# A change to a kernel

A Trainium2 kernel in Tile for eight cores. Each change is traced through the code before it is run; then its result is given, and at the end why.

## The inputs

From the reference program:

~~~python
kernel_name = 'mk_decoder_postln_d1_seqx_r8_f05ee3'
~~~

The reference program's inputs, by name, type and shape, before any split over the cores:

~~~text
x: bfloat16 [8, 128, 256]
ctx_2048: bfloat16 [8, 128, 256]
L0_attn_ln_g: bfloat16 [256]
L0_attn_ln_b: bfloat16 [256]
L0_attn_Wq: bfloat16 [256, 256]
L0_attn_bq: bfloat16 [256]
L0_attn_Wk: bfloat16 [256, 256]
L0_attn_bk: bfloat16 [256]
L0_attn_Wv: bfloat16 [256, 256]
L0_attn_bv: bfloat16 [256]
L0_attn_Wo: bfloat16 [256, 256]
L0_attn_bo: bfloat16 [256]
L0_xattn_ssm_kernel: bfloat16 [16, 256]
L0_xattn_D: bfloat16 [16]
L0_ffn_W_q: bfloat16 [256, 128]
L0_ffn_keys: bfloat16 [2, 64, 64]
L0_ffn_down_embed: bfloat16 [512, 256]
L0_ffn_up_embed: bfloat16 [512, 256]
L0_ffn_gate_w: bfloat16 [256, 1024]
L0_ffn_up_w: bfloat16 [256, 1024]
L0_ffn_down_w: bfloat16 [1024, 256]
~~~

## The kernel

This version passes the check below.

~~~python
import concourse.bass as bass
from concourse import mybir
from concourse.replica_groups import get_dma_mask_from_physical, logical_to_physical_core_id
BF = mybir.dt.bfloat16
F32 = mybir.dt.float32
ALU = mybir.AluOpType
ACT = mybir.ActivationFunctionType
AX = mybir.AxisListType
POOL = mybir.EngineType.Pool
SP = mybir.EngineType.SP
EPS = 1e-5
NEG = -1e30
BIG = 3e38
GROUP = [list(range(8))]
EIGHT = ("core_a", "core_b", "hbm")
LN_EXP = "natural_log_exp_and_others"
SILU = "silu_and_others"
def input_shard_spec():
    return {
        "x": (EIGHT, None, None),
        "ctx_2048": (EIGHT, None, None),
        "L0_ffn_keys": ("core_a", None, None),
    }
def _bits(mask):
    return bin(mask).count("1")
def _phys(base, rank):
    return logical_to_physical_core_id(base + rank)
def kernel(tc, ins, outs):
    nc = tc.nc
    out = outs[0]
    ins = {k: v[:] for k, v in ins.items()}
    with (
        tc.sbuf_pool(name="sb", bufs=1) as sb,
        tc.tile_pool(name="dr", bufs=1, space=bass.MemoryType.DRAM) as dr,
        tc.psum_pool(name="ps", bufs=1) as ps,
    ):
        rcv = sb.tile([128, 2, 72], F32, name="rcv")
        gat = [sb.tile([128, 4, 256], BF, name="gat%d" % k) for k in range(2)]
        with tc.collective(replica_groups=GROUP, shared_outs=[rcv[:], gat[0][:], gat[1][:]], sems=3) as cc:
            with tc.manual_schedule():
                _body(tc, nc, ins, out, sb, dr, ps, rcv, gat, cc)
def _body(tc, nc, ins, out, sb, dr, ps, rcv, gat, cc):
    V, A, P, T, S = nc.vector, nc.scalar, nc.gpsimd, nc.tensor, nc.sync
    def bank(k, shape=(128, 512), dt=F32, name=None):
        return ps.tile(list(shape), dt, tag="b%d" % k, bufs=1, name=name)
    def mm(o, l, r, start, stop):
        T.matmul(o, lhsT=l, rhs=r, start=start, stop=stop, skip_group_check=True)
    def new(shape, dt, name):
        return sb.tile(list(shape), dt, name=name)
    def row(ap):
        return ap.rearrange("(o d) -> o d", o=1)
    A.preload_act_table_set(LN_EXP)
    x = new([128, 256], BF, "x")
    S.dma_start(out=x[:], in_=ins["x"][0])
    ctx = new([128, 256], BF, "ctx")
    S.dma_start(out=ctx[:], in_=ins["ctx_2048"][0])
    kpad = new([16, 384], BF, "kpad")
    V.memset(kpad[:], 0.0)
    S.dma_start(out=kpad[:, 128:384], in_=ins["L0_xattn_ssm_kernel"])
    cols = new([128, 4, 2], BF, "cols")
    def column(eng, k, key):
        with nc.allow_non_contiguous_dma(reason="tiny vectors"):
            eng.dma_start(out=cols[:, k], in_=ins["L0_attn_" + key].rearrange("(c p) -> p c", p=128))
    def weight(name, n, key):
        t = new([128, 2, n], BF, name)
        S.dma_start(out=t[:], in_=ins[key].rearrange("(c p) n -> p c n", p=128))
        return t
    def rows(name, n, key):
        t = new([128, n, 256], BF, name)
        S.dma_start(out=t[:], in_=ins[key].rearrange("(c p) n -> p c n", p=128))
        return t
    column(S, 0, "ln_g")
    column(S, 1, "ln_b")
    wq = weight("wq", 256, "L0_attn_Wq")
    wk = weight("wk", 256, "L0_attn_Wk")
    wv = weight("wv", 256, "L0_attn_Wv")
    vec = new([1, 2, 256], BF, "vec")
    S.dma_start(out=vec[:, 0], in_=row(ins["L0_attn_bv"]))
    S.dma_start(out=vec[:, 1], in_=row(ins["L0_attn_bo"]))
    wr = weight("wr", 128, "L0_ffn_W_q")
    de = rows("de", 4, "L0_ffn_down_embed")
    kdram = dr.tile([16, 384], BF, name="kdram")
    toep = [new([128, 8, 256], BF, "toep%d" % g) for g in range(2)]
    kd = kdram[:]
    def toeplitz(g):
        S.dma_start(
            out=toep[g][:],
            in_=bass.AP(tensor=kd.tensor, offset=kd.offset + 1 + g * 8 * 384, ap=[[1, 128], [384, 8], [1, 256]]),
        )
    ident = new([128, 128], BF, "ident")
    V.memset(ident[:], 1.0)
    cmq = new([128, 128], BF, "cmq")
    V.memset(cmq[:], 0.0)
    warm = new([128, 512], BF, "warm")
    V.memset(warm[:], 0.0)
    cmk = new([128, 128], BF, "cmk")
    V.memset(cmk[:], BIG)
    ones = new([1, 128], BF, "ones")
    V.memset(ones[:], 1.0)
    eps_t = new([128, 1], F32, "eps_t")
    V.memset(eps_t[:], EPS)
    vaug = new([128, 16, 17], BF, "vaug")
    V.memset(vaug[:], 1.0)
    nmx = new([128, 4, 32], BF, "nmx")
    V.memset(nmx[:], 0.0)
    rmat = new([128, 128], BF, "rmat")
    V.memset(rmat[:], 0.0)
    keyz = new([128, 2, 64], BF, "keyz")
    V.memset(keyz[:], 0.0)
    P.affine_select(out=ident[:], in_=ident[:], pattern=[[-1, 128]], compare_op=ALU.is_equal, fill=0.0, base=0, channel_multiplier=1)
    P.affine_select(out=cmq[:], in_=cmq[:], pattern=[[-1, 128]], compare_op=ALU.is_ge, fill=NEG, base=0, channel_multiplier=1)
    dvec = new([16, 1], BF, "dvec")
    P.dma_start(out=dvec[:], in_=ins["L0_xattn_D"].rearrange("(p o) -> p o", o=1))
    column(P, 2, "bq")
    column(P, 3, "bk")
    perm = new([128, 128], BF, "perm")
    P.tensor_copy(perm.rearrange("p (i h) -> p i h", h=16), ident.rearrange("p (h i) -> p i h", i=8))
    P.affine_select(out=cmk[:], in_=cmk[:], pattern=[[1, 128]], compare_op=ALU.is_ge, fill=0.0, base=0, channel_multiplier=-1)
    P.tensor_tensor(kpad[:, 128:129], kpad[:, 128:129], dvec[:], ALU.add)
    P.dma_start(out=kdram[:], in_=kpad[:])
    pm = new([128, 2], F32, "pm")
    V.tensor_reduce(out=pm[:], in_=ident.rearrange("p (i a d) -> p a i d", i=4, a=2), axis=AX.XY, op=ALU.max)
    def ln_scale(st, n):
        mv = new([128, 2], F32, "mv" + n)
        V.bn_aggr(out=mv[:], in_=st)
        lg = new([128, 1], F32, "lg" + n)
        A.activation(out=lg[:], in_=mv[:, 1:2], func=ACT.Ln, bias=eps_t[:], scale=1.0)
        rs = new([128, 1], F32, "rs" + n)
        A.activation(out=rs[:], in_=lg[:], func=ACT.Exp, scale=-0.5)
        return mv, rs
    def sub_mean(dst, src, mv):
        V.tensor_scalar(out=dst, in0=src, scalar1=mv[:, 0:1], scalar2=None, op0=ALU.subtract)
    def times(eng, dst, src, s):
        eng.tensor_scalar(out=dst, in0=src, scalar1=s, scalar2=None, op0=ALU.mult)
    def causal_bias(t):
        mm(t[:], ident[:], cmq[:].rearrange("p (o k) -> p o k", o=1).broadcast_to([128, 4, 128]), True, False)
    def keep_warm(t, n):
        mm(t, warm[:, 0:128], warm[:, 0:n], False, False)
    warm_ps = bank(5, name="warm_ps")
    for k in range(2):
        mm(warm_ps[:], warm[:, 0:128], warm[:], True, True)
    st0 = new([128, 6], F32, "st0")
    V.bn_stats(out=st0[:], in_=x[:])
    mv0, rs0 = ln_scale(st0[:], "0")
    xc = new([128, 256], BF, "xc")
    sub_mean(xc[:], x[:], mv0)
    ctxr = new([128, 2, 128], BF, "ctxr")
    cx = ctx[:]
    V.tensor_copy(ctxr[:], bass.AP(tensor=cx.tensor, offset=cx.offset + 127, ap=[list(cx.ap[0]), [128, 2], [-1, 128]]))
    dg0 = new([128, 128], BF, "dg0")
    times(V, dg0[:], ident[:], rs0[:])
    s_t = [bank(i, name="s%d" % i) for i in range(4)]
    for i in range(4):
        causal_bias(s_t[i])
    xt_ps = [bank(k, (128, 128), name="xt_ps%d" % k) for k in (4, 6)]
    for c in range(2):
        mm(xt_ps[c][:], xc[:, c * 128:(c + 1) * 128], dg0[:], True, True)
    kc_ps = bank(7, (128, 2, 128), name="kc_ps")
    for m in range(2):
        mm(kc_ps[:, m], ctxr[:, m], perm[:], m == 0, m == 1)
    keep_warm(s_t[3][:, 0:256], 256)
    colf = new([128, 4, 2], F32, "colf")
    V.tensor_copy(colf[:, 0:2], cols[:, 0:2])
    xt = new([128, 2, 128], BF, "xt")
    V.tensor_scalar(out=xt[:, 0], in0=xt_ps[0][:], scalar1=colf[:, 0, 0:1], scalar2=colf[:, 1, 0:1], op0=ALU.mult, op1=ALU.add)
    A.activation(out=xt[:, 1], in_=xt_ps[1][:], func=ACT.Identity, scale=colf[:, 0, 1:2], bias=colf[:, 1, 1:2])
    kct = new([128, 2, 8, 16], BF, "kct")
    A.copy(kct[:], kc_ps.rearrange("p m (i h) -> p m i h", h=16))
    bqm = new([128, 2, 2], F32, "bqm")
    V.tensor_tensor(
        bqm[:],
        cols[:, 2:3].broadcast_to([128, 2, 2]),
        pm[:].rearrange("p (a o) -> p a o", o=1).broadcast_to([128, 2, 2]),
        ALU.mult,
    )
    toeplitz(0)
    toeplitz(1)
    for hf in range(2):
        S.dma_start(out=keyz[hf * 64:(hf + 1) * 64, hf], in_=ins["L0_ffn_keys"][0])
    wo = new([128, 2, 256], BF, "wo")
    for c in range(2):
        for i2 in range(2):
            S.dma_start(
                out=wo[i2 * 64:(i2 + 1) * 64, c],
                in_=ins["L0_attn_Wo"].rearrange("(b i r) n -> i b r n", i=4, r=32)[2 * c + i2],
            )
    wu = weight("wu", 1024, "L0_ffn_up_w")
    wg = weight("wg", 1024, "L0_ffn_gate_w")
    wd = rows("wd", 8, "L0_ffn_down_w")
    ue = rows("ue", 4, "L0_ffn_up_embed")
    q_ps = [bank(k, (128, 128), name="q_ps%d" % k) for k in (5, 6)]
    k_ps = [bank(k, (128, 128), name="k_ps%d" % k) for k in (4, 7)]
    for w, t in ((wq, q_ps), (wk, k_ps)):
        for b in range(2):
            for c in range(2):
                mm(t[b][:], w[:, c, b * 128:(b + 1) * 128], xt[:, c], c == 0, c == 1)
    qm = new([128, 2, 2, 128], BF, "qm")
    kt = new([128, 2, 128], BF, "kt")
    keep_warm(s_t[0][:], 512)
    def mask_queries(par):
        A.activation(out=qm[:, par, 0], in_=q_ps[0][:], func=ACT.Identity, scale=pm[:, par:par + 1], bias=bqm[:, par, 0:1])
        V.tensor_scalar(out=qm[:, par, 1], in0=q_ps[1][:], scalar1=pm[:, par:par + 1], scalar2=bqm[:, par, 1:2], op0=ALU.mult, op1=ALU.add)
    mask_queries(0)
    V.tensor_copy(colf[:, 3:4], cols[:, 3:4])
    mask_queries(1)
    A.activation(out=kt[:, 0], in_=k_ps[0][:], func=ACT.Identity, bias=colf[:, 3, 0:1])
    V.tensor_scalar(out=kt[:, 1], in0=k_ps[1][:], scalar1=colf[:, 3, 1:2], scalar2=None, op0=ALU.add)
    pick = new([128, 4, 128], BF, "pick")
    sel4 = new([128, 4], F32, "sel4")
    def rg(i):
        return slice(32 * i, 32 * i + 32)
    v_ps = bank(5, (128, 256), name="v_ps")
    for c in range(2):
        mm(v_ps[:], xt[:, c], wv[:, c], c == 0, False)
    for b in range(2):
        for par in range(2):
            for i in range(4):
                j = 2 * b + par
                mm(s_t[i][:, j * 128:(j + 1) * 128], qm[rg(i), par, b], kt[rg(i), b], False, j == 3)
    mm(v_ps[:], ones[:], vec[:, 0], False, True)
    A.copy(vaug[:, :, 0:16], v_ps.rearrange("p (h d) -> p h d", d=16))
    st_t = {i: bank(4 + i, name="st%d" % i) for i in range(4)}
    def scores_t(order):
        for b in range(2):
            for i in order:
                mm(st_t[i][:, b * 256:(b + 1) * 256], kt[rg(i), b], qm[rg(i), :, b], b == 0, False)
    scores_t((0, 2, 3))
    scores_t((1,))
    V.tensor_reduce(out=sel4[:], in_=ident.rearrange("p (i r) -> p r i", i=4)[:, 0:4, :], axis=AX.X, op=ALU.max)
    V.tensor_copy(pick[:], sel4[:].rearrange("p (j o) -> p j o", o=1).broadcast_to([128, 4, 128]))
    pt = new([128, 4, 4, 128], BF, "pt")
    nmt = new([128, 128], BF, "nmt")
    def row_max(i):
        V.tensor_reduce(out=nmx[:, i, 0:4], in_=s_t[i].rearrange("p (j k) -> p j k", j=4), axis=AX.X, op=ALU.max, negate=True)
    nm_ps = {}
    def max_t(i):
        nm_ps[i] = bank(i, (128, 128), name="nm%d" % i)
        mm(nm_ps[i][rg(i)], nmx[:, i], ident[:], True, True)
    def max_evac(eng, i):
        eng(nmt[rg(i)], nm_ps[i][rg(i)])
    def sub_max(i):
        for j in range(4):
            mm(st_t[i][:, j * 128:(j + 1) * 128], pick[rg(i), j], nmt[rg(i)], False, j == 3)
    def expo(i):
        A.activation(out=pt[:, i].rearrange("p j q -> p (j q)"), in_=st_t[i][:], func=ACT.Exp, scale=0.25)
    def causal(i):
        V.tensor_tensor(pt[:, i], pt[:, i], cmk[:].rearrange("p (o q) -> p o q", o=1).broadcast_to([128, 4, 128]), ALU.min)
    av_ps, avn = {}, {}
    avt = new([128, 2, 128], BF, "avt")
    at_ps = {}
    def values(i):
        c = i // 2
        if i % 2 == 0:
            av_ps[c] = bank(1 + c, (128, 2, 4, 17), name="av%d" % c)
        for j in range(4):
            mm(av_ps[c][:, i % 2, j], pt[:, i, j], vaug[:, 8 * (j // 2) + 2 * i + j % 2], True, True)
    rz = {}
    def inverse(c):
        rz[c] = new([128, 8], F32, "rz%d" % c)
        V.reciprocal(rz[c][:], av_ps[c].rearrange("p i j e -> p (i j) e")[:, :, 16])
    def average(c):
        avv = av_ps[c].rearrange("p i j e -> p (i j) e")
        avn[c] = new([128, 8, 16], BF, "avn%d" % c)
        V.tensor_tensor(avn[c][:], avv[:, :, 0:16], rz[c][:].rearrange("p (h o) -> p h o", o=1).broadcast_to([128, 8, 16]), ALU.mult)
    def turn(c):
        at_ps[c] = bank(3, (128, 128), BF, name="at%d" % c)
        T.transpose(at_ps[c][:], avn[c].rearrange("p h d -> p (h d)"), ident[:])
    kv = new([128, 2, 8, 8, 16], BF, "kv")
    cv = new([128, 2, 8, 8, 16], BF, "cv")
    cv_ps = {}
    for m in range(2):
        P.tensor_tensor(
            kv[:, m],
            kct[:, m].rearrange("p i (o h) -> p i o h", o=1).broadcast_to([128, 8, 8, 16]),
            kct[:, m].rearrange("p (o j) h -> p o j h", o=1).broadcast_to([128, 8, 8, 16]),
            ALU.mult,
        )
    def conv(hg):
        cv_ps[hg] = bank(4 + hg, (128, 4, 2, 64), name="cv%d" % hg)
        tp = toep[hg // 2]
        for k in range(4):
            h = 4 * hg + k
            mm(cv_ps[hg][:, k], tp[:, h % 8, 0:128], kv[:, :, :, :, h].rearrange("p m i j -> p m (i j)"), k == 0, False)
            mm(cv_ps[hg][:, k, 1], tp[:, h % 8, 128:256], kv[:, 0, :, :, h].rearrange("p i j -> p (i j)"), False, k == 3)
    def conv_evac(eng, hg):
        eng(
            cv[:, :, :, :, 4 * hg:4 * hg + 4].rearrange("p m i j h -> p m (i j) h"),
            cv_ps[hg].rearrange("p h m ij -> p m ij h"),
        )
    for i in range(4):
        row_max(i)
    max_t(0)
    max_evac(A.copy, 0)
    keep_warm(st_t[3][:, 0:256], 256)
    max_t(1)
    max_evac(A.copy, 1)
    sub_max(0)
    expo(0)
    sub_max(1)
    max_t(2)
    max_evac(A.copy, 2)
    expo(1)
    max_t(3)
    max_evac(V.tensor_copy, 3)
    sub_max(2)
    expo(2)
    x1_ps = bank(0, (128, 256), name="x1_ps")
    mm(x1_ps[:], ones[:], vec[:, 1], True, False)
    sub_max(3)
    expo(3)
    causal(0)
    causal(1)
    conv(0)
    values(0)
    conv(1)
    values(1)
    causal(2)
    inverse(0)
    mm(x1_ps[:], ident[:], x[:], False, False)
    values(2)
    causal(3)
    keep_warm(x1_ps[:], 256)
    values(3)
    average(0)
    conv_evac(A.copy, 0)
    turn(0)
    A.copy(avt[:, 0], at_ps[0][:])
    conv_evac(A.copy, 1)
    inverse(1)
    average(1)
    conv(2)
    turn(1)
    V.tensor_copy(avt[:, 1], at_ps[1][:])
    mm(x1_ps[:], avt[:, 0], wo[:, 0], False, False)
    mm(x1_ps[:], avt[:, 1], wo[:, 1], False, True)
    conv_evac(A.copy, 2)
    conv(3)
    permt = new([128, 128], BF, "permt")
    P.tensor_copy(permt.rearrange("p (h i) -> p h i", i=8), ident.rearrange("p (i h) -> p h i", h=16))
    halves = new([128, 128], BF, "halves")
    P.tensor_copy(halves.rearrange("p (s f) -> p s f", f=2), ident.rearrange("p (f s) -> p s f", f=2))
    st1 = new([128, 6], F32, "st1")
    V.bn_stats(out=st1[:], in_=x1_ps[:])
    mv1, rs1 = ln_scale(st1[:], "1")
    x1c = new([128, 256], BF, "x1c")
    sub_mean(x1c[:], x1_ps[:], mv1)
    perms = new([128, 128], BF, "perms")
    times(V, perms[:], perm[:], rs1[:])
    conv_evac(A.copy, 3)
    wrt_ps = bank(4, (128, 2, 128), BF, name="wrt_ps")
    for c in range(2):
        T.transpose(wrt_ps[:, c], wr[:, c], ident[:])
    wrt = new([128, 2, 128], BF, "wrt")
    wqk = new([128, 2, 2, 64], BF, "wqk")
    det = new([128, 2, 4, 128], BF, "det")
    det_ps = {}
    def turn_down(c):
        det_ps[c] = bank(5 + c, (128, 4, 128), BF, name="det_ps%d" % c)
        for b in range(4):
            T.transpose(det_ps[c][:, b], de[:, b, c * 128:(c + 1) * 128], ident[:])
    turn_down(0)
    qt_ps = [bank(k, (128, 128), name="qt_ps%d" % k) for k in (1, 0)]
    for m in range(2):
        mm(qt_ps[m][:], x1c[:, m * 128:(m + 1) * 128], perms[:], True, True)
    qx = new([128, 2, 8, 16], BF, "qx")
    V.tensor_copy(qx[:, 0].rearrange("p i h -> p (i h)"), qt_ps[0][:])
    A.copy(qx[:, 1].rearrange("p i h -> p (i h)"), qt_ps[1][:])
    x2_ps = [bank(2 + m, (128, 128), name="x2_ps%d" % m) for m in range(2)]
    for m in range(2):
        mm(x2_ps[m][:], perms[:], x1c[:, m * 128:(m + 1) * 128], True, False)
    pr = new([128, 2, 8, 8, 16], BF, "pr")
    def product(eng, m, i0, i1):
        eng.tensor_tensor(
            pr[:, m, i0:i1],
            cv[:, m, i0:i1],
            qx[:, m, i0:i1].rearrange("p i (o h) -> p i o h", o=1).broadcast_to([128, i1 - i0, 8, 16]),
            ALU.mult,
        )
    def collect(m, i0, i1):
        for i in range(i0, i1):
            mm(x2_ps[m][:], pr[:, m, i].rearrange("p j h -> p (j h)"), ident[:], False, i == 7)
    A.copy(wrt[:], wrt_ps[:])
    A.copy(det[:, 0], det_ps[0][:])
    wqk_ps = bank(7, (128, 2, 128), name="wqk_ps")
    turn_down(1)
    product(P, 1, 5, 8)
    product(V, 0, 0, 4)
    collect(0, 0, 4)
    product(V, 0, 4, 8)
    for c in range(2):
        mm(wqk_ps[:, c], wrt[:, c], keyz.rearrange("p h k -> p (h k)"), c == 0, c == 1)
    A.copy(wqk.rearrange("p c h k -> p c (h k)"), wqk_ps[:])
    collect(0, 4, 8)
    product(V, 1, 0, 5)
    A.copy(det[:, 1], det_ps[1][:])
    collect(1, 0, 5)
    collect(1, 5, 8)
    idle_ps = bank(0, name="idle_ps")
    for k in range(3):
        mm(idle_ps[:], warm[:, 0:128], warm[:], True, True)
    st2 = new([128, 2, 6], F32, "st2")
    for m in range(2):
        V.bn_stats(out=st2[:, m], in_=x2_ps[m][:])
    mv2, rs2 = ln_scale(st2[:], "2")
    A.preload_act_table_set(SILU)
    x2c = new([128, 256], BF, "x2c")
    for m in range(2):
        sub_mean(x2c[:, m * 128:(m + 1) * 128], x2_ps[m][:], mv2)
    permts = new([128, 128], BF, "permts")
    times(V, permts[:], permt[:], rs2[:])
    t2_ps = [bank(0, (128, 128), name="t2_ps0"), bank(1, (128, 128), name="t2_ps1")]
    for c in range(2):
        mm(t2_ps[c][:], x2c[:, c * 128:(c + 1) * 128], permts[:], True, True)
    t2 = new([128, 2, 128], BF, "t2")
    for c in range(2):
        V.tensor_copy(t2[:, c], t2_ps[c][:])
    r_ps = [bank(k, (128, 2, 64), name="r_ps%d" % k) for k in (2, 3)]
    for k in range(2):
        for c in range(2):
            for hf in range(2):
                for d in range(2):
                    mm(r_ps[k][64 * hf:64 * hf + 64, d], t2[:, c, 64 * d:64 * d + 64], wqk[:, c, hf], d == 0 and c == 0, d == 1 and c == 1)
    snd = new([128, 2, 72], F32, "snd")
    for d in range(2):
        V.max(out=snd[:, d, 0:8], in_=r_ps[0][:, d])
    A.copy(snd[:, :, 8:72], r_ps[1][:])
    for arm in tc.SwitchCoreId([POOL], n=128):
        c = arm.logical % 8
        base = arm.logical - c
        for d in range(2):
            ph = _phys(base, 2 * (c % 4) + d)
            n = 16 if c < 4 else 72
            cc.remote_dma(
                rcv[:, c // 4, 0:n], snd[:, d, 0:n], remote_sem=cc.sems[0], pid=ph % 8,
                routing_id=arm.pa.rid, dma_engine_mask=get_dma_mask_from_physical(int(arm), ph),
            )
        tot = sum(_bits(get_dma_mask_from_physical(_phys(base, s), int(arm))) for s in (c // 2, 4 + c // 2))
        cc.wait_inc(cc.sems[0], tot, acquire=[rcv[:]])
    def blocks(t, w, b2):
        for b in range(4):
            blk = 4 * b2 + b
            for c in range(2):
                mm(t[:, b * 128:(b + 1) * 128], w[:, c, blk * 128:(blk + 1) * 128], t2[:, c], b == 0 and c == 0, b == 3 and c == 1)
    sg = new([128, 2, 512], BF, "sg")
    hh = new([128, 8, 128], BF, "hh")
    sz = new([128, 4, 128], BF, "sz")
    g_ps = [bank(k, name="g_ps%d" % k) for k in (6, 7)]
    for b2 in range(2):
        blocks(g_ps[b2], wg, b2)
        A.activation(out=sg[:, b2], in_=g_ps[b2][:], func=ACT.Silu)
    z_ps = bank(2, name="z_ps")
    for b in range(4):
        for c in range(2):
            mm(z_ps[:, b * 128:(b + 1) * 128], det[:, c, b], t2[:, c], b == 0 and c == 0, b == 3 and c == 1)
    A.activation(out=sz.rearrange("p b t -> p (b t)"), in_=z_ps[:], func=ACT.Silu)
    A.preload_act_table_set(LN_EXP)
    u_ps = [bank(4 + b2, name="u_ps%d" % b2) for b2 in range(2)]
    for b2 in range(2):
        blocks(u_ps[b2], wu, b2)
    o_ps = bank(3, (128, 256), name="o_ps")
    mm(o_ps[:], permts[:], x2c[:], True, False)
    for k in range(4):
        keep_warm(o_ps[:], 256)
    ext, ey, eyt = rcv[:, 0, 0:8], rcv[:, 1, 8:72], rcv[:, 1, 0:8]
    xs = new([128, 16], F32, "xs")
    def sums(eng, dst, a, b, na, n2):
        eng.tensor_tensor(
            dst,
            a.rearrange("p (a o) -> p a o", o=1).broadcast_to([128, na, n2]),
            b.rearrange("p (o b) -> p o b", o=1).broadcast_to([128, na, n2]),
            ALU.add,
        )
    p64 = new([128, 8, 8], F32, "p64")
    p512 = [new([128, 4, 64], F32, "p512%d" % k) for k in range(2)]
    e512 = [new([128, 256], F32, "e512%d" % k) for k in range(2)]
    t8 = new([128, 8], F32, "t8")
    e8 = new([128, 8], F32, "e8")
    gw = new([128, 2, 256], BF, "gw")
    acc = new([128, 2], F32, "acc")
    zs = new([128, 1], F32, "zs")
    rzs = new([128, 1], F32, "rzs")
    dz = new([128, 128], BF, "dz")
    V.tensor_scalar(out=xs[:], in0=rcv[:, 0, 0:16], scalar1=ext[:, 0:1], scalar2=eyt[:, 0:1], op0=ALU.subtract, op1=ALU.subtract)
    sums(V, p64[:], xs[:, 0:8], eyt, 8, 8)
    for k in range(2):
        sums(P, p512[k][:], xs[:, 8 + 4 * k:12 + 4 * k], ey, 4, 64)
    V.max(out=t8[:], in_=p64.rearrange("p a b -> p (a b)"))
    A.activation(out=e8[:], in_=t8[:], func=ACT.Exp, accum_out=zs[:])
    for k in range(2):
        A.activation(out=e512[k][:], in_=p512[k].rearrange("p a b -> p (a b)"), func=ACT.Exp)
    def hidden(k):
        V.tensor_tensor(hh[:, 4 * k:4 * k + 4].rearrange("p b t -> p (b t)"), u_ps[k][:], sg[:, k], ALU.mult)
    def gate(k):
        pf = p512[k].rearrange("p a b -> p (a b)")
        V.scalar_tensor_tensor(out=gw[:, k], in0=pf, scalar=t8[:, 7:8], in1=e512[k][:], op0=ALU.is_ge, op1=ALU.mult, accum_out=acc[:, k:k + 1])
    def turn_gate(k):
        for b in range(2):
            mm(gt_ps[k][:, b], gw[:, k, b * 128:b * 128 + 128], dz[:], b == 0, (k, b) == (0, 1))
    def dense(k):
        for b in range(4 * k, 4 * k + 4):
            mm(o_ps[:], hh[:, b], wd[:, b], False, False)
    def weigh(k):
        V.tensor_tensor(we[:, 2 * k:2 * k + 2], gt_ps[k][:], sz[:, 2 * k:2 * k + 2], ALU.mult)
    def sparse(k):
        for b in range(2 * k, 2 * k + 2):
            mm(o_ps[:], we[:, b], ue[:, b], False, b == 3)
    gt_ps = [bank(k, (128, 2, 128), name="gt_ps%d" % k) for k in range(2)]
    we = new([128, 4, 128], BF, "we")
    hidden(0)
    hidden(1)
    V.reciprocal(rzs[:], zs[:])
    times(P, dz[:], halves[:], rzs[:])
    dense(0)
    for k in range(2):
        keep_warm(o_ps[:], 256)
    dense(1)
    gate(0)
    turn_gate(0)
    gate(1)
    turn_gate(1)
    V.scalar_tensor_tensor(out=rmat[:, 127:128], in0=zs[:], scalar=acc[:, 0:1], in1=acc[:, 1:2], op0=ALU.subtract, op1=ALU.subtract)
    mm(gt_ps[1][:, 1], rmat[:], dz[:], False, True)
    weigh(0)
    sparse(0)
    weigh(1)
    sparse(1)
    st3 = new([128, 6], F32, "st3")
    V.bn_stats(out=st3[:], in_=o_ps[:])
    mv3, rs3 = ln_scale(st3[:], "3")
    oc = new([128, 256], F32, "oc")
    sub_mean(oc[:], o_ps[:], mv3)
    o = new([128, 256], BF, "o")
    times(V, o[:], oc[:], rs3[:])
    for arm in tc.SwitchCoreId([POOL, SP], n=128):
        c = arm.logical % 8
        base = arm.logical - c
        if c != 0:
            ph = _phys(base, 0)
            cc.remote_dma(
                gat[c % 2][:, c // 2], o[:], remote_sem=cc.sems[1 + c % 2], pid=ph % 8,
                routing_id=arm.pa.rid, dma_engine_mask=get_dma_mask_from_physical(int(arm), ph),
            )
        else:
            nc.sync.dma_start(out=out[0], in_=o[:])
            per = out.rearrange("(b k) p d -> k p b d", k=2)
            for k in range(2):
                first = 1 - k
                tot = sum(_bits(get_dma_mask_from_physical(_phys(base, s), int(arm))) for s in range(2 - k, 8, 2))
                cc.wait_inc(cc.sems[1 + k], tot, acquire=[gat[k][:]])
                nc.sync.dma_start(out=per[k][:, first:], in_=gat[k][:, first:])
~~~

## The check

Each version is built for the chip and then run in the instruction-level simulator with its race detector on. The run must end, and the outputs must be finite and agree with the reference within bounds. A version can fail by a data race, a semaphore race, a deadlock, NaN or inf, wrong values, a read of memory that it has not written, or a refusal by the build. The simulator fills memory that was never written with NaN and refuses most reads of bytes that still belong to an earlier tile. Tile gives a tile its slot at its first write; tiles of one tag take their slots in the order in which the code first writes them, while other ready work may be reordered; a deadlock over slots is found when the kernel is built.

## Change 1, to the kernel above

~~~diff
--- before.py
+++ after.py
@@ -123,10 +123,8 @@
     def ln_scale(st, n):
         mv = new([128, 2], F32, "mv" + n)
         V.bn_aggr(out=mv[:], in_=st)
-        lg = new([128, 1], F32, "lg" + n)
-        A.activation(out=lg[:], in_=mv[:, 1:2], func=ACT.Ln, bias=eps_t[:], scale=1.0)
         rs = new([128, 1], F32, "rs" + n)
-        A.activation(out=rs[:], in_=lg[:], func=ACT.Exp, scale=-0.5)
+        P.tensor_scalar(out=rs[:], in0=mv[:, 1:2], scalar1=EPS, scalar2=-0.5, op0=ALU.add, op1=ALU.pow)
         return mv, rs
     def sub_mean(dst, src, mv):
         V.tensor_scalar(out=dst, in0=src, scalar1=mv[:, 0:1], scalar2=None, op0=ALU.subtract)
~~~

### Trace

1. The diff has one hunk, in `ln_scale`.
 - The tile `lg`+n ([128, 1] F32) is gone, together with the ScalarE `Ln` and `Exp`.
 - One GpSimd `tensor_scalar` now writes `rs`+n from `mv[:, 1:2]`, adding EPS and raising to -0.5.
 - The function is called four times: "0", "1", "2", "3".
 - No PSUM bank or collective semaphore is touched. `eps_t` loses its only reader.

2. Are the operands legal for GpSimd? The Trainium skill's PSUM page says GpSimd cannot touch PSUM. `mv` and `rs` both come from `new`, hence from the SBUF pool `sb`, and both scalars are immediates. The PSUM inputs (`x1_ps`, `x2_ps`, `o_ps`) are read by `V.bn_stats`, which stays on VectorE. Input and output are each [128, 1] F32, so shapes agree and no narrow dtype appears. This closes for memory and shape. Whether GpSimd offers `pow`, the Trainium skill does not say; that remains as a risk.

3. Is the value right? `bn_aggr` leaves the mean in column 0 (`sub_mean` reads `mv[:, 0:1]`) and the variance in column 1 (the old `Ln` read `mv[:, 1:2]`). The old code computed exp(-0.5 * ln(var + eps)), which is (var + eps)^-0.5. The new code computes (var + EPS) first with `op0`, then the power with `op1`; the operand order is in0 op scalar, so the base is the variance. With variance 1 it gives 0.999995; with variance 0 it gives about 316. The base is positive, so no NaN arises. The result is kept in F32.

4. Who writes before the read? `V.bn_aggr(out=mv[:], ...)` precedes the new line and `times(V, ..., rs[:])` follows it in every call. The edges are VectorE to GpSimd to VectorE over whole tiles, and Tile tracks accesses and generates semaphores. `sub_mean` reads only `mv`, beside the GpSimd read: two reads, no conflict. The removed tile `lg` has no other reader.

5. Can the GpSimd queue block? The queue is in program order.
 - Call "0": earlier work includes the `affine_select` calls, `dvec`, the `bq` and `bk` columns, the `perm` copy, the `kpad` add and the `kdram` DMA. These wait on VectorE memsets and input loads, all issued before. `V.tensor_reduce(out=pm[:]...)` waits on `ident` from GpSimd, which also precedes. `bn_aggr` follows `pm`, so no cycle.
 - Call "1": the neighbours before are the `kv` products, then `permt` and `halves`, which need `kct` and `ident`. None needs `rs1`. After it comes `product(P, 1, 5, 8)`, which needs `qx`, reached through `perms` and so `rs1`; that wait runs forward only.
 - Call "2": the preceding GpSimd product feeds `collect(1, 5, 8)`, then `bn_stats`, then the new line. The next GpSimd work is the first switch.
 - Call "3": the first switch's `wait_inc` and the `p512` sums and `dz` are all behind it, and all feed `o_ps`. The final switch sends `o`, which needs `rs3`; the new line is issued before it.
 Every wait points to earlier code, so the deadlock question closes.

6. Does a GpSimd instruction read partitions another Q7 core just wrote? The Trainium skill's GPSIMD page warns that consecutive Pool instructions are no barrier between cores. Here `mv` is written by VectorE and `rs` is read by VectorE; the power is lane by lane. The warning has nothing to act on. Shared-port contention with VectorE blocks one side only for a time.

7. Does removing the ScalarE pair break a table set? `A.preload_act_table_set(LN_EXP)` still stands at the top and covers the `expo` calls. `A.preload_act_table_set(SILU)` follows call "2" and is followed by `Silu` calls. The second LN_EXP preload still serves `e8` and `e512`. `Identity` and copy are, per the Trainium skill's ScalarE page, filler in every set. Nothing needs `Ln` now.

8. Did the removed pair order anything else? ScalarE used to wait for VectorE's `bn_aggr` before, for instance, `conv_evac(A.copy, 3)`. That copy reads `cv_ps[3]` and writes its own `cv` slice, with dependencies on those tiles. Bank reuse by `wrt_ps` (bank 4) and `qt_ps` (banks 1 and 0) follows tile releases, and cross-core `rcv` reads follow `wait_inc`. No printed line leans on the lost wait. `eps_t` is written and unread, which reads nothing stale. SBUF shrinks.

9. Weighing: the riskiest new access is GpSimd's read of `mv3` and write of `rs3` just before the final send, closed by `times(V, o[:], oc[:], rs3[:])` standing between it and `o[:]` in `cc.remote_dma`. The one open point is acceptance of `pow` on this engine. The forecast is a pass, with a build refusal as the main alternative.

Verdict before the run: it passes the check (chance of passing: 84 in 100).

### Result

The version was refused by the build.

~~~text
AssertionError: tensor_scalar on nc.gpsimd: op0=add and op1=pow must each be one of bypass, add, subtract, mult, max, min, is_equal, is_gt, is_ge, is_le, is_lt, the Pool engine's TENSOR_SCALAR op set (neuron-cc: NCC_IXCG966 "Instruction engine check failed (Pool)"; a bit-vector op pair is a Vector-engine-only form there, NCC_IBIR766). not_equal and the bit-vector ops run on nc.vector.tensor_scalar; divide, pow, mod and abs_max on neither engine's tensor_scalar
~~~

## Trying a fix

The message refuses `tensor_scalar` on `nc.gpsimd` with `op0=add` and `op1=pow`. Only the line that writes `rs` in `ln_scale` carries that pair, and step 2 of the trace had left precisely this point open, as a risk. `add` is in the printed op set, `pow` is not, and the message rules `pow` out for VectorE's `tensor_scalar` too, so moving the line to `V` is no cure. No other printed line uses `pow`; `times(P, dz[:], ...)` uses `mult`. A repair that keeps the aim of the change has to supply (var + EPS)^-0.5 from allowed operations without bringing back the ScalarE pair. Newton's step y * (1.5 - 0.5 * v * y * y) needs only `mult` and `add`, so it stays on GpSimd. Its start is 2 / (1 + v), one `V.reciprocal`, which never exceeds v^-0.5.

~~~diff
--- before.py
+++ after.py
@@ -125,5 +125,14 @@
         V.bn_aggr(out=mv[:], in_=st)
         rs = new([128, 1], F32, "rs" + n)
-        P.tensor_scalar(out=rs[:], in0=mv[:, 1:2], scalar1=EPS, scalar2=-0.5, op0=ALU.add, op1=ALU.pow)
+        hv = new([128, 1], F32, "hv" + n)
+        P.tensor_scalar(out=hv[:], in0=mv[:, 1:2], scalar1=EPS, scalar2=-0.5, op0=ALU.add, op1=ALU.mult)
+        nt = new([128, 1], F32, "nt" + n)
+        P.tensor_scalar(out=nt[:], in0=hv[:], scalar1=-1.0, scalar2=0.5, op0=ALU.mult, op1=ALU.add)
+        V.reciprocal(rs[:], nt[:])
+        for _ in range(20):
+            P.tensor_tensor(nt[:], rs[:], rs[:], ALU.mult)
+            P.tensor_tensor(nt[:], nt[:], hv[:], ALU.mult)
+            P.tensor_scalar(out=nt[:], in0=nt[:], scalar1=1.5, scalar2=None, op0=ALU.add)
+            P.tensor_tensor(rs[:], rs[:], nt[:], ALU.mult)
         return mv, rs
     def sub_mean(dst, src, mv):
~~~

Every GpSimd `tensor_scalar` now uses only `add` and `mult`, so the refusal goes. The start lies at or below the root, and a small y grows by nearly 1.5 a step; 20 steps cover v from the floor 1e-5 to about 1e6. The new risks are a variance beyond that range and the long in-place chain on `nt` and `rs`, whose accesses Tile orders. The added SBUF is two [128, 1] tiles per call. A pass is likely. Chance of passing: 85 in 100.

The patched version passed the check.

The run confirms that the refusal is gone and that values stay within bounds on the checked inputs; the patched version was not run on a chip. It does not prove the stated variance range, or that 20 steps are needed. The patch cures the fault and keeps ScalarE out of `ln_scale`. It gives up the single instruction: each call now issues 82 on GpSimd and one `V.reciprocal`. The steps could also stand on VectorE.

## Why change 1 failed

The case turns on a build rule, which comes from the message: both operations of a Pool `tensor_scalar` must belong to that engine's set. The first traced call, `ln_scale(st0[:], "0")`, is enough to stop the build; no schedule, data or semaphore takes part. Before the change, `func=ACT.Ln` with `bias=eps_t[:]` and then `func=ACT.Exp, scale=-0.5` formed the inverse root on ScalarE, so these lines asked no `tensor_scalar` for a power.

On a chip. The build refuses this version, so no program exists and nothing reaches a chip.

The trace in hindsight. Step 2 reached the deciding place and left it open: "that remains as a risk". Step 9 repeats the point and names a build refusal as the main alternative, yet forecasts a pass, which the verdict puts at 84 in 100; acceptance was in effect assumed. The printed code gave a warning: every other `tensor_scalar` uses only `subtract`, `mult` or `add`, and the kernel spelled the inverse root as `Ln` then `Exp`. That does not prove refusal, but an operation new to the kernel on an engine with a limited operation set called for a much lower figure.

The "Every wait points to earlier code" reasoning in step 5 concerns a program that was never built. The pass of the patched version, which computes `rs` on GpSimd and VectorE, bears out that this placement need not deadlock, though its instructions are not those that the step traced. Step 3 holds on the value, and step 7 on the table sets.

To carry over. When a change puts a new operation into a `tensor_scalar`, or moves one to another engine, check each of `op0` and `op1` against the operation set of the engine that will run it; for Pool the message's list has no `pow`, the message rules `pow` out for VectorE's `tensor_scalar` as well, and an operation not established as allowed should weigh heavily towards a refusal.
